# A change to a kernel

A Trainium2 kernel in raw Bass. Each change is traced through the code before it is run; then its result is given, and at the end why.

## The inputs

From the reference program:

~~~python
kernel_name = 'mk_macaron_d2_jaxref_r8_04b47e'
~~~

The reference program's inputs, by name, type and shape:

~~~text
L0_attn_x: float32 [8, 1024, 128]
L0_attn_W_in: float32 [128, 512]
L0_attn_conv_w: float32 [256, 1, 4]
L0_attn_W_x: float32 [256, 32]
L0_attn_W_dt: float32 [16, 256]
L0_attn_b_dt: float32 [256]
L0_attn_W_Bp: float32 [16, 256]
L0_attn_D_param: float32 [256]
L0_attn_W_out: float32 [256, 128]
L0_ffn_ln_w: float32 [128]
L0_ffn_Wg: float32 [128, 8]
L0_ffn_bg: float32 [8]
L0_ffn_W1a: float32 [8, 128, 512]
L0_ffn_b1a: float32 [8, 512]
L0_ffn_W1b: float32 [8, 128, 512]
L0_ffn_b1b: float32 [8, 512]
L0_ffn_W2: float32 [8, 512, 128]
L0_ffn_b2: float32 [8, 128]
L1_attn_in_proj_w: float32 [512, 128]
L1_attn_conv_w: float32 [256, 1, 4]
L1_attn_conv_b: float32 [256]
L1_attn_x_proj_w: float32 [192, 64]
L1_attn_dt_proj_w: float32 [256, 16]
L1_attn_dt_proj_b: float32 [256]
L1_attn_A_log: float32 [256, 16]
L1_attn_Dskip: float32 [256]
L1_attn_out_proj_w: float32 [128, 256]
L1_ffn_router_w: float32 [8, 128]
L1_ffn_w1: float32 [8, 128, 512]
L1_ffn_w2: float32 [8, 512, 128]
~~~

## The kernel

This version passes the check below. Parts that the changes do not touch are left out, as marked.

~~~python
import numpy as np
import concourse.bass as bass
from concourse import mybir
from contextlib import ExitStack, contextmanager
F32 = mybir.dt.float32
BF16 = mybir.dt.bfloat16
I32 = mybir.dt.int32
ALU = mybir.AluOpType
ACT = mybir.ActivationFunctionType
AX = mybir.AxisListType
P = 128
D = 128
SEQS = 8
SEQ = 1024
# ... lines 15 to 23 left out
LN_EPS = 1e-5
RMS_EPS = float(np.finfo(np.float32).eps)
GRP = 4
NG = NT // GRP
INNER = 256
HALVES = INNER // P
CONV = 4
def wait(eng, sem, value):
    if isinstance(value, int) and value <= 0:
        return
    eng.wait_ge(sem, value)
# ... lines 35 to 46 left out
def at(t, size=1):
    return slice(t * size, (t + 1) * size) if isinstance(t, int) else bass.ds(t * size, size)
# ... lines 49 to 59 left out
    before = nc.snapshot_sems()
# ... lines 61 to 108 left out
def row_statistics(nc, c, tag, mean, rstd, rms, loads):
    with ExitStack() as ctx:
        stats = ctx.enter_context(nc.sbuf_tensor(f"{tag}_stats", [P, NT, 6], F32))
        var = ctx.enter_context(nc.sbuf_tensor(f"{tag}_var", [P, NT], F32))
        dif = ctx.enter_context(nc.sbuf_tensor(f"{tag}_dif", [P, NT], F32))
# ... lines 114 to 143 left out
def moe(nc, c, tag, gated, w, gather):
# ... lines 145 to 148 left out
    with ExitStack() as ctx:
        def sb(name, shape, dt=F32):
            return ctx.enter_context(nc.sbuf_tensor(f"{tag}_{name}", shape, dt))
        def sem(name):
            return nc.alloc_semaphore(f"{tag}_{name}")
        packs = sb("packs", [P, E, PACK])
        gate_w = sb("gate_w", [D, E])
        rstd = sb("rstd", [P, NT])
        mean = sb("mean", [P, NT])
        weight, get_i = c.weight, c.get_i
# ... lines 159 to 179 left out
        with ExitStack() as rc:
            def rsb(name, shape, dt=F32):
                return rc.enter_context(nc.sbuf_tensor(f"{tag}_{name}", shape, dt))
# ... lines 183 to 203 left out
            keep = rsb("keep", [P, NT])
# ... lines 205 to 218 left out
            def rsem(name):
                return nc.alloc_semaphore(f"{tag}_{name}")
# ... lines 221 to 375 left out
                def turn(g, slot):
                    pe.wait_ge(xs_ready, g * GRP + GRP)
                    wait(pe, copied, g - 1)
                    for k in range(GRP):
                        ins = nc.tensor.transpose(tps[slot % 2][:, at(k, P)], xs[:, slot, k, :], c.ident[:, :])
                    ins.then_inc(transposed, 1)
# ... lines 382 to 475 left out
        with ExitStack() as rc:
            def rsb(name, shape, dt=F32):
                return rc.enter_context(nc.sbuf_tensor(f"{tag}_{name}", shape, dt))
            def bank(name):
                return rc.enter_context(nc.psum_tensor(f"{tag}_{name}", [P, 2, BLK], F32))
            def rsem(name):
                return nc.alloc_semaphore(f"{tag}_{name}")
            rows = rsb("rows", [P, 2, 2, D])
# ... lines 484 to 506 left out
            y_ready = rsem("y_ready")
# ... lines 508 to 527 left out
                def turn(b, slot):
                    pe.wait_ge(rows_loaded[slot], fills(b) * 32 + 32)
                    wait(pe, rowsT_ready, b)
                    for r in range(2):
                        ins = nc.tensor.transpose(T_ps[:, r, 0:P], rows[:, slot, r, :], c.ident[:, :])
                    ins.then_inc(rows_used, 1)
# ... lines 534 to 679 left out
        with ExitStack() as rc:
# ... lines 681 to 701 left out
            def _(dve):
                def fill(g, slot):
                    wait(dve, gathered[slot], (g // 2) * per)
                    for k in range(2):
                        nc.vector.tensor_copy(stage_i[:, slot, k, :], get_i[k][:, at(g, GRP)]).then_inc(index_staged, 1)
                def add(g, slot, last=False):
# ... lines 708 to 710 left out
                    for k in range(2):
# ... lines 712 to 716 left out
                        if k == 0:
                            dve.wait_ge(added, g * 2 * GRP + GRP)
# ... lines 719 to 726 left out
class Combined:
    TILES = SEQ // P
    LINKS = 7
    def __init__(self, nc, c, tag, sb, got):
        self.nc, self.c, self.got = nc, c, got
        self.mean = sb("mean", [P, NT])
        self.rstd = sb("rstd", [P, NT])
        self.index = sb("got_index", [P, 2, self.TILES], I32)
        self.stats = sb("stats", [P, self.TILES, 6])
# ... lines 736 to 738 left out
        def sem(name):
            return nc.alloc_semaphore(f"{tag}_{name}")
        self.index_staged, self.begun, self.gathered = sem("index_staged"), sem("get_begun"), sem("gathered")
        self.added, self.stat_step, self.link_step = sem("added"), sem("stat_step"), sem("stat_link")
        self.var_ready, self.root_ready, self.summed = sem("var_ready"), sem("root_ready"), sem("summed")
    def gather(self, pool, s):
        nc, n = self.nc, self.TILES
        wait(pool, self.added, s * 2 * n)
        for k in range(2):
            nc.gpsimd.tensor_copy(self.index[:, k, :], self.c.get_i[k][:, at(s, n)]).then_inc(self.index_staged, 1)
        pool.wait_ge(self.index_staged, s * 2 + 2)
        pool.sem_inc(self.begun, 1)
        for j in range(n):
            for k in range(2):
                pool.indirect_dma_start(self.got[:, k, j, :], None, self.c.rows_out,
                                        bass.IndirectOffsetOnAxis(self.index[:, k, j:j + 1], 0)
                                        ).then_inc(self.gathered, 16)
# ... lines 756 to 758 left out
    def add(self, dve, s):
        nc, c, n = self.nc, self.c, self.TILES
        dve.wait_ge(self.gathered, s * (2 * n * 16) + 2 * n * 16)
        for k in range(2):
            for j in range(n):
                t = s * n + j
                nc.vector.scalar_tensor_tensor(
                    out=c.x[:, at(t), :], in0=self.got[:, k, j, :].unsqueeze(1), scalar=c.weight[k][:, at(t)],
                    in1=c.x[:, at(t), :], op0=ALU.mult, op1=ALU.add).then_inc(self.added, 1)
            dve.wait_ge(self.added, s * 2 * n + (k + 1) * n)
        dve.sem_inc(self.summed, 1)
        for j in range(n):
            nc.vector.bn_stats(self.stats[:, j:j + 1, :], c.x[:, at(s * n + j), :]).then_inc(self.stat_step, 1)
        dve.wait_ge(self.stat_step, s * n + n)
        stats, dif, var, mean = self.stats, self.dif[:, :], self.var[:, :], self.mean[:, at(s, n)]
        self.link(dve, s, 0, nc.vector.tensor_tensor(dif, stats[:, :, 1], stats[:, :, 4], ALU.subtract))
        self.link(dve, s, 1, nc.vector.tensor_tensor(dif, dif, dif, ALU.mult))
        self.link(dve, s, 2, nc.vector.tensor_tensor(var, stats[:, :, 2], stats[:, :, 5], ALU.add))
        self.link(dve, s, 3, nc.vector.tensor_scalar(dif, dif, 0.25, LN_EPS, ALU.mult, ALU.add))
        nc.vector.scalar_tensor_tensor(out=var, in0=var, scalar=1.0 / D, in1=dif,
                                       op0=ALU.mult, op1=ALU.add).then_inc(self.var_ready, 1)
        self.link(dve, s, 4, nc.vector.tensor_tensor(mean, stats[:, :, 1], stats[:, :, 4], ALU.add))
        self.link(dve, s, 5, nc.vector.tensor_scalar(mean, mean, 0.5, None, ALU.mult))
    def take_root(self, act, s):
        act.wait_ge(self.var_ready, s + 1)
        self.nc.scalar.activation(self.root[:, :], self.var[:, :], ACT.Sqrt).then_inc(self.root_ready, 1)
    def invert(self, dve, s):
        dve.wait_ge(self.root_ready, s + 1)
        self.link(dve, s, 6, self.nc.vector.reciprocal(self.rstd[:, at(s, self.TILES)], self.root[:, :]))
# ... lines 788 to 812 stand in the diff
        z = [sb(f"z{i}", [P, HALVES, SEQ]) for i in range(2)]
        xp = sb("xp", [PAIR, SEQ])
# ... lines 815 to 924 stand in the diff
                    use = Use("out", s, g)
                    use.fill(pe)
                    for j in range(GRP):
                        for h in range(HALVES):
# ... lines 929 to 1055 stand in the diff
                    nc.vector.tensor_tensor_scan(y[:, h, :], keep[:, h, :], ub[:, h, :], 0.0,
# ... lines 1057 to 1090 stand in the diff
    TILES = SEQ // P
    ALLN = HALVES * NS
    PAIR = 2 * NS
    RING = 3
    STEPS = SEQS * ALLN
    with ExitStack() as ctx:
        def sb(name, shape, dt=F32):
            return ctx.enter_context(nc.sbuf_tensor(f"{tag}_{name}", shape, dt))
        def sem(name):
            return nc.alloc_semaphore(f"{tag}_{name}")
        def ps(name, width):
            return ctx.enter_context(nc.psum_tensor(f"{tag}_{name}", [P, width], F32))
        bc_rows = nc.dram_tensor(f"{tag}_bc_rows", [2, HALVES, 2, 2, NS, SEQ], F32, kind="Internal").ap()
        w_z = sb("w_z", [D, INNER])
        w_conv = sb("w_conv", [D, CONV, INNER])
        w_out = sb("w_out", [P, HALVES, D])
        w_xd = sb("w_xd", [P, HALVES, 3, 2, NS])
        w_dt = sb("w_dt", [PAIR, HALVES, P])
        d_skip = sb("d_skip", [P, HALVES])
        dt_b = sb("dt_b", [P, HALVES])
# ... lines 1111 to 1113 left out
        got = sb("got", [P, 2, TILES, D])
        index = sb("index", [P, 2, TILES], I32)
        stats = sb("stats", [P, TILES, 6])
        moments = sb("moments", [P, TILES, 2])
        rstd = sb("rstd", [P, TILES])
        spread = sb("spread", [P, TILES])
        minus_half = sb("minus_half", [P, TILES])
        shift = sb("shift", [P, TILES])
        xn = sb("xn", [P, TILES, D])
        xnT = sb("xnT", [D, CONV - 1 + SEQ])
# ... lines 1124 to 1131 left out
        taps = e[:, :, :].rearrange("p h t -> p (h t)")[:, 0:CONV * INNER].rearrange("p (k i) -> p k i", k=CONV)
# ... lines 1133 to 1139 left out
        banks = [ps(f"bank{i}", 512) for i in range(2)]
        loaded, cleared, conv_taps, decay_ready = sem("loaded"), sem("cleared"), sem("conv_taps"), sem("decay_ready")
        index_staged, gathered, added, stat_done = sem("index_staged"), sem("gathered"), sem("added"), sem("stat_done")
        moments_done, norm_step, xn_ready, abs_done = sem("moments_done"), sem("norm_step"), sem("xn_ready"), sem("abs_done")
        spread_ready, u_ready, z_ready = sem("spread_ready"), sem("u_ready"), sem("z_ready")
        bc_stored, soft_act, soft_pool = sem("bc_stored"), sem("soft_act"), sem("soft_pool")
        B_loaded = [sem(f"B_loaded{i}") for i in range(RING)]
        C_loaded = [sem(f"C_loaded{i}") for i in range(RING)]
        dA_ready, dBu_ready, scanned, prod_ready = sem("dA_ready"), sem("dBu_ready"), sem("scanned"), sem("prod_ready")
        prod_used, y_ready, y_gated = sem("prod_used"), sem("y_ready"), sem("y_gated")
        full = [sem(f"bank{i}_full") for i in range(2)]
        free = [sem(f"bank{i}_free") for i in range(2)]
        order = []
# ... lines 1153 to 1164 left out
        place = {key: i for i, key in enumerate(order)}
        class Use:
# ... lines 1167 to 1170 left out
            def fill(self, eng):
                wait(eng, self.free, self.before)
            def read(self, eng):
                eng.wait_ge(self.full, self.before + 1)
            def taken(self, eng):
                eng.wait_ge(self.free, self.before + 1)
        def windows(step, slot, step_last=False):
# ... lines 1178 to 1186 left out
        LOADS = 16 * (4 + 4 + 2 * 2 * HALVES)
        block = ctx.enter_context(nc.Block())
        @block.sync
        def _(sp):
            def load(dst, src, **kw):
                sp.dma_start(dst, src, **kw).then_inc(loaded, 16)
# ... lines 1193 to 1256 left out
            def gather(t, i):
                k, j = i // TILES, i % TILES
                if t > 0:
                    Use("sum", t - 1, 3).read(pool)
                pool.indirect_dma_start(got[:, k, j, :], None, c.rows_out,
                                        bass.IndirectOffsetOnAxis(index[:, k, j:j + 1], 0)).then_inc(gathered, 16)
            def take_root(t):
                pool.wait_ge(spread_ready, t * 2 + 2)
                nc.gpsimd.tensor_tensor(rstd[:, :], spread[:, :], minus_half[:, :], ALU.pow).then_inc(norm_step, 1)
                pool.wait_ge(norm_step, t * 2 + 1)
                nc.gpsimd.tensor_tensor(shift[:, :], shift[:, :], rstd[:, :], ALU.mult).then_inc(norm_step, 1)
# ... lines 1268 to 1284 left out
            def gate(s, h):
                pool.wait_ge(y_ready, s * HALVES + h + 1)
                pool.wait_ge(z_ready, s + 1)
                nc.gpsimd.tensor_tensor(y[:, h, :], y[:, h, :], z[:, h, :], ALU.mult).then_inc(y_gated, 1)
# ... lines 1289 to 1351 left out
            def turn_rows(t, g):
                use = Use("turned", t, g)
                pe.wait_ge(xn_ready, t * TILES + (g + 1) * GRP)
                use.fill(pe)
                for k in range(GRP):
                    ins = nc.tensor.transpose(use.ps[:, at(k, P)], xn[:, g * GRP + k, :], c.ident[:, :])
                ins.then_inc(use.full, 1)
# ... lines 1359 to 1426 left out
            def normalise(t):
                act.wait_ge(norm_step, t * 2 + 2)
                if t > 0:
                    Use("turned", t - 1, 1).read(act)
                for j in range(TILES):
                    nc.scalar.activation(xn[:, j:j + 1, :], c.x[:, at(t * TILES + j), :], ACT.Identity,
                                         scale=rstd[:, j:j + 1], bias=shift[:, j:j + 1]).then_inc(xn_ready, 1)
            def rows_turned(t, g):
                use = Use("turned", t, g)
                use.read(act)
                nc.scalar.copy(xnT[:, CONV - 1 + g * 512:CONV - 1 + (g + 1) * 512], use.ps[:, :]).then_inc(use.free, 1)
            def convolved(t, k):
                use = Use("conv", t, k)
                use.read(act)
                wait(act, y_ready, (t - 1) * HALVES)
                nc.scalar.activation(u[t % 2][:, k // HC, at(k % HC, 512)], use.ps[:, :], ACT.Identity,
                                     bias=conv_b[:, k // HC:k // HC + 1]).then_inc(use.free, 1)
# ... lines 1444 to 1528 left out
        def _(dve):
# ... lines 1530 to 1538 left out
            def statistics(t):
                dve.wait_ge(added, (t + 1) * 4)
                for j in range(TILES):
                    nc.vector.bn_stats(stats[:, j:j + 1, :], c.x[:, at(t * TILES + j), :]).then_inc(stat_done, 1)
# ... lines 1543 to 1550 left out
            def add_out(s, g):
                use = Use("out", s, g)
                use.read(dve)
                rows = at(s * 2 + g, GRP)
                nc.vector.tensor_tensor(c.x[:, rows, :], c.x[:, rows, :],
                                        use.ps[:, :].rearrange("p (j d) -> p j d", j=GRP), ALU.add).then_inc(use.free, 1)
# ... lines 1557 to 1563 left out
            def step(q):
# ... lines 1565 to 1567 left out
                nc.vector.tensor_tensor_scan(dA[q % 2][:, :], dA[q % 2][:, :], dBu[q % RING][:, :], 0.0,
                                             ALU.mult, ALU.add).then_inc(scanned, 1)
                if n == 0 and q > 0:
                    finish((q - 1) // ALLN, half_of(q - 1)[0])
                dve.wait_ge(scanned, q + 1)
# ... lines 1573 to 1588 left out
            dve.wait_ge(loaded, LOADS)
            for tap in range(CONV):
                nc.vector.tensor_tensor(w_conv[:, tap, :], w_u, taps[:, tap, :], ALU.mult).then_inc(conv_taps, 1)
            windows(step, slot)
def store_result(nc, c, out):
    with ExitStack() as ctx:
# ... lines 1595 to 1598 left out
        def _(sp):
            for q in range(4):
                sp.dma_start(o_v[:, at(q, NT // 4), :], c.x[:, at(q, NT // 4), :]).then_inc(stored, 16)
            sp.wait_ge(stored, 64)
def program(nc, a, out, stages=range(6)):
    with ExitStack() as ctx:
        def sb(name, shape, dt=F32):
            return ctx.enter_context(nc.sbuf_tensor(name, shape, dt))
        c = Core()
        c.x = sb("x_res", [P, NT, D])
        c.ident = sb("ident", [P, P])
        c.before = sb("before", [P, P], BF16)
        c.ones_bf = sb("ones_bf", [P, P], BF16)
        c.ones_f = sb("ones_f", [P, NT])
        c.weight = [sb(f"weight{k}", [P, NT]) for k in range(2)]
        c.get_i = [sb(f"get{k}", [P, NT], I32) for k in range(2)]
# ... lines 1615 to 1617 left out
        c.low = sb("low", [P, P])
# ... lines 1619 to 1621 left out
        c.rows_out = nc.dram_tensor("rows_out", [ROWS, D], F32, kind="Internal").ap()
        load_and_constants(nc, c, a["L0_attn_x"])
        def moe0(tag, gather):
# ... lines 1625 to 1628 left out
                 "b1a": a["L0_ffn_b1a"], "b1b": a["L0_ffn_b1b"], "b2": a["L0_ffn_b2"],
                 "n_loads": 2 + FC + 2 * FC + 1}
            moe(nc, c, tag, True, w, gather)
        def moe1(tag, gather):
            w = {"gate": a["L1_ffn_router_w"].rearrange("e d -> d e"),
                 "up": [(a["L1_ffn_w1"].rearrange("e d f -> d e f"), 0, F)],
                 "down": [a["L1_ffn_w2"][:, at(k, P), :].rearrange("e f d -> f e d") for k in range(FC)],
                 "n_loads": 1 + FC}
# ... lines 1637 to 1643 stand in the diff
            selective_scan(nc, c, tag, {
                "w_in": a["in_proj_T"], "w_out": a["out_proj_T"], "taps": a["conv_taps"],
                "conv_b": a["L1_attn_conv_b"], "d_skip": a["L1_attn_Dskip"], "dt_b": a["L1_attn_dt_proj_b"],
                "a_log": a["L1_attn_A_log"], "w_x": a["x_proj_T"], "w_dt": a["dt_proj_T"]})
        steps = [lambda: moe0("m0", False), lambda: scan0("s0"), lambda: moe0("m1", True),
                 lambda: moe1("m2", False), lambda: scan1("s1"), lambda: moe1("m3", True)]
        for s in stages:
            with layer_semaphores(nc):
                steps[s]()
        store_result(nc, c, out)
def laid_out(inputs):
    a = {k: np.ascontiguousarray(v) for k, v in inputs.items()}
    def by_turns(v):
        return np.ascontiguousarray(v.reshape(-1, HALVES, 2, P // 2, v.shape[-1]).transpose(0, 1, 3, 2, 4)).reshape(v.shape)
    a["in_proj_T"] = np.ascontiguousarray(by_turns(a["L1_attn_in_proj_w"]).T)
    a["out_proj_T"] = by_turns(np.ascontiguousarray(a["L1_attn_out_proj_w"].T))
    for name in ("L1_attn_conv_b", "L1_attn_Dskip", "L1_attn_dt_proj_b"):
# ... lines 1661 to 1666 stand in the diff
                 "L1_attn_conv_w"):
        del a[name]
    return a
def kernel(**inputs):
    import concourse.bacc as bacc
    from concourse.bass_utils import run_bass_kernel_spmd
    nc = bacc.Bacc("TRN2", target_bir_lowering=False, num_devices=1)
    arrays = laid_out(inputs)
    aps = {k: nc.dram_tensor(f"in_{k}", v.shape, mybir.dt.from_np(v.dtype), kind="ExternalInput").ap()
           for k, v in arrays.items()}
    out = nc.dram_tensor("out_x", (SEQS, SEQ, D), F32, kind="ExternalOutput").ap()
# ... lines 1678 to 1680 left out
~~~

## The check

Each version is built for the chip and then run in the instruction-level simulator with its race detector on. The run must end, and the outputs must be finite and agree with the reference within bounds. A version can fail by a data race, a semaphore race, a deadlock, NaN or inf, wrong values, a read of memory that it has not written, or a refusal by the build. The simulator fills memory that was never written with NaN and refuses most reads of bytes that still belong to an earlier tile.

## Change 1, to the kernel above

~~~diff
--- before.py
+++ after.py
@@ -788,25 +788,36 @@
 def gated_scan(nc, c, tag, w):
     NS = 16
     HC = SEQ // 512
+    TILES = SEQ // P
     PAIR = 2 * NS
+    BANKS = 8
+    ON_PE = (0,)
+    ON_DVE = tuple(m for m in range(HALVES) if m not in ON_PE)
     with ExitStack() as ctx:
         def sb(name, shape, dt=F32):
             return ctx.enter_context(nc.sbuf_tensor(f"{tag}_{name}", shape, dt))
         def sem(name):
             return nc.alloc_semaphore(f"{tag}_{name}")
-        got = sb("got", [P, 2, SEQ // P, D])
-        combined = Combined(nc, c, tag, sb, got)
-        mean, rstd = combined.mean, combined.rstd
         w_in = sb("w_in", [D, 2 * INNER])
+        w_conv = sb("w_conv", [D, CONV, INNER])
+        tap_rows = sb("tap_rows", [D, CONV, INNER])
+        taps = sb("taps", [P, HALVES, CONV])
         w_out = sb("w_out", [P, HALVES, D])
         w_x = sb("w_x", [P, HALVES, PAIR])
         w_dt = sb("w_dt", [PAIR, INNER])
         w_b = sb("w_b", [PAIR, INNER])
-        taps = sb("taps", [P, HALVES, CONV])
         d_skip = sb("d_skip", [P, HALVES])
         dt_b = sb("dt_b", [P, HALVES])
-        xn = sb("xn", [P, SEQ // P, D])
-        xnT = sb("xnT", [D, SEQ])
+        minus_half = sb("minus_half", [P, TILES])
+        got = sb("got", [P, 2, TILES, D])
+        index = sb("index", [P, 2, TILES], I32)
+        stats = sb("stats", [P, TILES, 6])
+        moments = sb("moments", [P, TILES, 2])
+        spread = sb("spread", [P, TILES])
+        rstd = sb("rstd", [P, TILES])
+        shift = sb("shift", [P, TILES])
+        xn = sb("xn", [P, TILES, D])
+        xnT = sb("xnT", [D, CONV - 1 + SEQ])
         xpad = sb("xpad", [P, HALVES, CONV - 1 + SEQ])
         conv = sb("conv", [P, HALVES, SEQ])
         u = [sb(f"u{i}", [P, HALVES, SEQ]) for i in range(2)]
@@ -815,110 +826,99 @@
         keep = sb("keep", [P, HALVES, SEQ])
         ub = sb("ub", [P, HALVES, SEQ])
         y = sb("y", [P, HALVES, SEQ])
-        loaded, cleared = sem("loaded"), sem("cleared")
-        xn_ready, xpad_ready, conv_step, conv_ready = sem("xn_ready"), sem("xpad_ready"), sem("conv_step"), sem("conv_ready")
-        u_ready, exp_ready, log_ready, soft_step = sem("u_ready"), sem("exp_ready"), sem("log_ready"), sem("soft_step")
-        scanned, y_ready, y_gated = sem("scanned"), sem("y_ready"), sem("y_gated")
-        ROLES = {"turned": (1, 2), "proj": (2, 4 * HC), "low": (1, HC), "wide": (2, 2 * HALVES * HC), "out": (2, 2)}
-        ps = {r: [ctx.enter_context(nc.psum_tensor(f"{tag}_{r}{i}", [P, 512], F32)) for i in range(n)]
-              for r, (n, _) in ROLES.items()}
-        full = {r: [sem(f"{r}{i}_full") for i in range(n)] for r, (n, _) in ROLES.items()}
-        free = {r: [sem(f"{r}{i}_free") for i in range(n)] for r, (n, _) in ROLES.items()}
+        banks = [ctx.enter_context(nc.psum_tensor(f"{tag}_bank{i}", [P, 512], F32)) for i in range(BANKS)]
+        full = [sem(f"bank{i}_full") for i in range(BANKS)]
+        free = [sem(f"bank{i}_free") for i in range(BANKS)]
+        loaded, cleared, conv_taps = sem("loaded"), sem("cleared"), sem("conv_taps")
+        index_staged, gathered, added, stat_done = sem("index_staged"), sem("gathered"), sem("added"), sem("stat_done")
+        moments_done, spread_ready, norm_step, xn_ready = (
+            sem("moments_done"), sem("spread_ready"), sem("norm_step"), sem("xn_ready"))
+        xpad_ready, conv_step, u_ready = sem("xpad_ready"), sem("conv_step"), sem("u_ready")
+        exp_ready, log_ready, clamped, scanned = sem("exp_ready"), sem("log_ready"), sem("clamped"), sem("scanned")
+        y_ready, y_gated = sem("y_ready"), sem("y_gated")
+        def has(s):
+            return 0 <= s < SEQS
+        order = []
+        for v in range(-3, SEQS + 1):
+            for s, uses in ((v - 1, (("out", 2),)), (v + 1, (("in", HALVES * HC), ("z", HALVES * HC))), (v + 2, (("turned", 2),)),
+                            (v + 1, (("low", HC), ("wide", 2 * HALVES * HC))), (v + 3, (("sum", 4),))):
+                if has(s):
+                    order += [(role, s, k) for role, n in uses for k in range(n)]
+        place = {key: i for i, key in enumerate(order)}
         class Use:
             def __init__(self, role, s, k):
-                n, uses = ROLES[role]
-                self.before = s * (uses // n) + k // n
-                self.ps, self.full, self.free = ps[role][k % n], full[role][k % n], free[role][k % n]
-            def fill(self, pe):
-                wait(pe, self.free, self.before)
+                i = place[role, s, k]
+                self.before = i // BANKS
+                self.ps, self.full, self.free = banks[i % BANKS], full[i % BANKS], free[i % BANKS]
+            def fill(self, eng):
+                wait(eng, self.free, self.before)
             def read(self, eng):
                 eng.wait_ge(self.full, self.before + 1)
             def taken(self, eng):
                 eng.wait_ge(self.free, self.before + 1)
-        def turns(eng, turn):
-            turn(0, 0, True, False)
-            turn(1, 1, False, False)
-            with eng.Fori(1, (SEQS - 2) // 2) as i:
-                turn(i * 2, 0, False, False)
-                turn(i * 2 + 1, 1, False, False)
-            turn(SEQS - 2, 0, False, False)
-            turn(SEQS - 1, 1, False, True)
-        def has(s):
-            return not isinstance(s, int) or s < SEQS
+        in_order = [(m, cc) for m in ON_DVE + ON_PE for cc in range(HC)]
+        LOADS = 10 * 16
         block = ctx.enter_context(nc.Block())
-        LOADS = 8 * 16
         @block.sync
         def _(sp):
             def load(dst, src, **kw):
                 sp.dma_start(dst, src, **kw).then_inc(loaded, 16)
             load(w_in[:, :], w["w_in"])
+            load(tap_rows[:, :, :], w["taps"].rearrange("(a k) i -> a k i", a=1).to_broadcast([P, CONV, INNER]))
+            load(taps[:, :, :], w["conv_w"].rearrange("(h p) o k -> p h (o k)", p=P))
             load(w_out[:, :, :], w["w_out"].rearrange("(h p) d -> p h d", p=P))
-            load(taps[:, :, :], w["conv_w"].rearrange("(h p) o k -> p h (o k)", p=P))
             load(d_skip[:, :], w["d_skip"].rearrange("(h p) -> p h", p=P), allow_slow_non_contiguous=True)
             load(dt_b[:, :], w["dt_b"].rearrange("(h p) -> p h", p=P), allow_slow_non_contiguous=True)
-            load(w_x[:, :, :], w["w_x"].rearrange("(h p) r -> p h r", p=P))
-            sp.wait_ge(cleared, 3)
+            load(w_x[:, 0, :], w["w_x"][0:P, :])
+            load(w_x[:, 1, :], w["w_x"][P:2 * P, :])
+            sp.wait_ge(cleared, 5)
             load(w_dt[0:NS, :], w["w_dt"])
             load(w_b[NS:PAIR, :], w["w_b"])
+            sp.wait_ge(loaded, LOADS)
         @block.gpsimd
         def _(pool):
             nc.gpsimd.memset(xpad[:, :, 0:CONV - 1], 0.0).then_inc(cleared, 1)
+            nc.gpsimd.memset(xnT[:, 0:CONV - 1], 0.0).then_inc(cleared, 1)
+            nc.gpsimd.memset(minus_half[:, :], -0.5).then_inc(cleared, 1)
             nc.gpsimd.memset(w_b[:, :], 0.0).then_inc(cleared, 1)
             nc.gpsimd.memset(w_dt[:, :], 0.0).then_inc(cleared, 1)
-            def gate(s, slot):
-                for h in range(HALVES):
-                    pool.wait_ge(y_ready, s * HALVES + h + 1)
-                    if h == 0:
-                        for k in range(2 * HC, 4 * HC):
-                            Use("proj", s, k).taken(pool)
-                    nc.gpsimd.tensor_tensor(y[:, h, :], y[:, h, :], z[slot][:, h, :], ALU.mult).then_inc(y_gated, 1)
-            def turn(s, slot, first, last):
-                if not first:
-                    gate(s - 1, 1 - slot)
-                if has(s + 2):
-                    combined.gather(pool, s + 2)
-            combined.gather(pool, 0)
-            combined.gather(pool, 1)
-            turns(pool, turn)
-            gate(SEQS - 1, 1)
+            def gather(t, part):
+                if part == 0:
+                    wait(pool, gathered, t * 2 * TILES * 16)
+                    for k in range(2):
+                        nc.gpsimd.tensor_copy(index[:, k, :], c.get_i[k][:, at(t, TILES)]).then_inc(index_staged, 1)
+                    pool.wait_ge(index_staged, t * 2 + 2)
+                    if t > 0:
+                        for k in range(4):
+                            Use("sum", t - 1, k).read(pool)
+                for j in range(2 * part, 2 * part + 2):
+                    for k in range(2):
+                        pool.indirect_dma_start(got[:, k, j, :], None, c.rows_out,
+                                                bass.IndirectOffsetOnAxis(index[:, k, j:j + 1], 0)).then_inc(gathered, 16)
+            def take_root(t):
+                pool.wait_ge(spread_ready, t * 2 + 2)
+                nc.gpsimd.tensor_tensor(rstd[:, :], spread[:, :], minus_half[:, :], ALU.pow).then_inc(norm_step, 1)
+                pool.wait_ge(norm_step, t * 2 + 1)
+                nc.gpsimd.tensor_tensor(shift[:, :], shift[:, :], rstd[:, :], ALU.mult).then_inc(norm_step, 1)
+            def gate(s, h):
+                pool.wait_ge(y_ready, s * HALVES + h + 1)
+                for k in range(HALVES * HC):
+                    Use("z", s, k).taken(pool)
+                nc.gpsimd.tensor_tensor(y[:, h, :], y[:, h, :], z[s % 2][:, h, :], ALU.mult).then_inc(y_gated, 1)
+            pool.wait_ge(cleared, 5)
+            for v in range(-3, SEQS + 1):
+                for part in range(4):
+                    if has(v + 3):
+                        gather(v + 3, part)
+                    if has(v + 2) and part == 0:
+                        take_root(v + 2)
+                    if has(v) and part >= 2:
+                        gate(v, part - 2)
         @block.tensor
         def _(pe):
             pe.wait_ge(loaded, LOADS)
-            def turn_rows(s):
-                for g in range(2):
-                    pe.wait_ge(xn_ready, s * 8 + (g + 1) * GRP)
-                    use = Use("turned", s, g)
-                    use.fill(pe)
-                    for k in range(GRP):
-                        ins = nc.tensor.transpose(use.ps[:, at(k, P)], xn[:, g * GRP + k, :], c.ident[:, :])
-                    ins.then_inc(use.full, 1)
-            def project_in(s):
-                Use("turned", s, 1).taken(pe)
-                for m in range(2 * HALVES):
-                    for cc in range(HC):
-                        use = Use("proj", s, m * HC + cc)
-                        use.fill(pe)
-                        nc.tensor.matmul(use.ps[:, :], w_in[:, at(m, P)], xnT[:, at(cc, 512)],
-                                         start=True, stop=True).then_inc(use.full, 1)
-            def middle(s, slot):
-                pe.wait_ge(u_ready, s * HALVES + HALVES)
-                for cc in range(HC):
-                    use = Use("low", s, cc)
-                    use.fill(pe)
-                    for h in range(HALVES):
-                        ins = nc.tensor.matmul(use.ps[0:PAIR, :], w_x[:, h, :], u[slot][:, h, at(cc, 512)],
-                                               start=(h == 0), stop=(h == HALVES - 1))
-                    ins.then_inc(use.full, 1)
-                Use("low", s, HC - 1).taken(pe)
-                k = 0
-                for wt in (w_dt, w_b):
-                    for h in range(HALVES):
-                        for cc in range(HC):
-                            use = Use("wide", s, k)
-                            k += 1
-                            use.fill(pe)
-                            nc.tensor.matmul(use.ps[:, :], wt[:, at(h, P)], xp[:, at(cc, 512)],
-                                             start=True, stop=True).then_inc(use.full, 1)
+            pe.wait_ge(cleared, 5)
+            pe.wait_ge(conv_taps, CONV)
             def project_out(s):
                 pe.wait_ge(y_gated, s * HALVES + HALVES)
                 for g in range(2):
@@ -929,127 +929,188 @@
                             ins = nc.tensor.matmul(use.ps[:, at(j, P)], y[:, h, at(g * GRP + j, P)], w_out[:, h, :],
                                                    start=(h == 0), stop=(h == HALVES - 1))
                     ins.then_inc(use.full, 1)
-            def turn(s, slot, first, last):
-                if not last:
-                    turn_rows(s + 1)
-                middle(s, slot)
-                if not last:
-                    project_in(s + 1)
-                if not first:
-                    project_out(s - 1)
-            turn_rows(0)
-            project_in(0)
-            turns(pe, turn)
-            project_out(SEQS - 1)
+            def project_in(t):
+                for g in range(2):
+                    Use("turned", t, g).taken(pe)
+                for k, (m, cc) in enumerate(in_order):
+                    use = Use("in", t, k)
+                    use.fill(pe)
+                    if m in ON_PE:
+                        for tap in range(CONV):
+                            ins = nc.tensor.matmul(use.ps[:, :], w_conv[:, tap, at(m, P)],
+                                                   xnT[:, cc * 512 + tap:cc * 512 + tap + 512],
+                                                   start=(tap == 0), stop=(tap == CONV - 1))
+                    else:
+                        ins = nc.tensor.matmul(use.ps[:, :], w_in[:, at(m, P)],
+                                               xnT[:, CONV - 1 + cc * 512:CONV - 1 + (cc + 1) * 512], start=True, stop=True)
+                    ins.then_inc(use.full, 1)
+                for k in range(HALVES * HC):
+                    use = Use("z", t, k)
+                    use.fill(pe)
+                    nc.tensor.matmul(use.ps[:, :], w_in[:, at(HALVES + k // HC, P)],
+                                     xnT[:, CONV - 1 + k % HC * 512:CONV - 1 + (k % HC + 1) * 512],
+                                     start=True, stop=True).then_inc(use.full, 1)
+            def turn_rows(t):
+                for g in range(2):
+                    use = Use("turned", t, g)
+                    pe.wait_ge(xn_ready, t * TILES + (g + 1) * GRP)
+                    use.fill(pe)
+                    for k in range(GRP):
+                        ins = nc.tensor.transpose(use.ps[:, at(k, P)], xn[:, g * GRP + k, :], c.ident[:, :])
+                    ins.then_inc(use.full, 1)
+            def project_low(t):
+                pe.wait_ge(u_ready, t * HALVES + HALVES)
+                for cc in range(HC):
+                    use = Use("low", t, cc)
+                    use.fill(pe)
+                    for h in range(HALVES):
+                        ins = nc.tensor.matmul(use.ps[0:PAIR, :], w_x[:, h, :], u[t % 2][:, h, at(cc, 512)],
+                                               start=(h == 0), stop=(h == HALVES - 1))
+                    ins.then_inc(use.full, 1)
+            def project_wide(t):
+                for cc in range(HC):
+                    Use("low", t, cc).taken(pe)
+                for k in range(2 * HALVES * HC):
+                    use = Use("wide", t, k)
+                    use.fill(pe)
+                    nc.tensor.matmul(use.ps[:, :], (w_dt, w_b)[k // (HALVES * HC)][:, at(k // HC % HALVES, P)],
+                                     xp[:, at(k % HC, 512)], start=True, stop=True).then_inc(use.full, 1)
+            for v in range(-3, SEQS + 1):
+                if has(v - 1):
+                    project_out(v - 1)
+                if has(v + 1):
+                    project_in(v + 1)
+                if has(v + 2):
+                    turn_rows(v + 2)
+                if has(v + 1):
+                    project_low(v + 1)
+                    project_wide(v + 1)
         @block.scalar
         def _(act):
             act.wait_ge(loaded, LOADS)
-            act.wait_ge(cleared, 1)
-            def rows_turned(s):
-                for g in range(2):
-                    use = Use("turned", s, g)
-                    use.read(act)
-                    if g == 0 and not (isinstance(s, int) and s == 0):
-                        Use("proj", s - 1, 4 * HC - 1).read(act)
-                        Use("proj", s - 1, 4 * HC - 2).read(act)
-                    nc.scalar.copy(xnT[:, at(g, 512)], use.ps[:, :]).then_inc(use.free, 1)
-            def projected(s, slot):
-                wait(act, conv_ready, s * HALVES)
-                wait(act, u_ready, s * HALVES)
-                for m in range(HALVES):
-                    for cc in range(HC):
-                        use = Use("proj", s, m * HC + cc)
-                        use.read(act)
-                        nc.scalar.copy(xpad[:, m, CONV - 1 + cc * 512:CONV - 1 + (cc + 1) * 512], use.ps[:, :]).then_inc(xpad_ready, 1)
-                        nc.scalar.activation(conv[:, m, at(cc, 512)], use.ps[:, :], ACT.Copy,
-                                             scale=taps[:, m, CONV - 1:CONV]).then_inc(use.free, 1)
-                wait(act, y_gated, (s - 1) * HALVES)
-                for m in range(HALVES):
-                    for cc in range(HC):
-                        use = Use("proj", s, (HALVES + m) * HC + cc)
-                        use.read(act)
-                        nc.scalar.activation(z[slot][:, m, at(cc, 512)], use.ps[:, :], ACT.Silu).then_inc(use.free, 1)
-                wait(act, y_ready, (s - 1) * HALVES)
-                for m in range(HALVES):
-                    act.wait_ge(conv_ready, s * HALVES + m + 1)
-                    nc.scalar.activation(u[slot][:, m, :], conv[:, m, :], ACT.Silu).then_inc(u_ready, 1)
-            def middle(s):
-                for cc in range(HC):
-                    use = Use("low", s, cc)
-                    use.read(act)
-                    if cc == 0 and not (isinstance(s, int) and s == 0):
-                        for k in (2 * HALVES * HC - 2, 2 * HALVES * HC - 1):
-                            Use("wide", s - 1, k).read(act)
-                    nc.scalar.copy(xp[:, at(cc, 512)], use.ps[0:PAIR, :]).then_inc(use.free, 1)
+            act.wait_ge(cleared, 5)
+            def keep_of(s):
                 for k in (HALVES * HC - 2, HALVES * HC - 1):
                     Use("wide", s, k).taken(act)
                 nc.scalar.activation(keep[:, :, :], keep[:, :, :], ACT.Exp).then_inc(exp_ready, 1)
                 act.wait_ge(exp_ready, s + 1)
                 nc.scalar.activation(keep[:, :, :], keep[:, :, :], ACT.Ln, bias=1.0).then_inc(log_ready, 1)
-            def turn(s, slot, first, last):
-                if not last:
-                    rows_turned(s + 1)
-                middle(s)
-                if not last:
-                    projected(s + 1, 1 - slot)
-                if has(s + 2):
-                    combined.take_root(act, s + 2)
-            combined.take_root(act, 0)
-            rows_turned(0)
-            combined.take_root(act, 1)
-            projected(0, 0)
-            turns(act, turn)
+            def normalise(t):
+                act.wait_ge(norm_step, t * 2 + 2)
+                if t > 0:
+                    Use("turned", t - 1, 1).read(act)
+                for j in range(TILES):
+                    nc.scalar.activation(xn[:, j:j + 1, :], c.x[:, at(t * TILES + j), :], ACT.Identity,
+                                         scale=rstd[:, j:j + 1], bias=shift[:, j:j + 1]).then_inc(xn_ready, 1)
+            def projected(t):
+                wait(act, y_ready, (t - 2) * HALVES + HALVES)
+                for k, (m, cc) in enumerate(in_order):
+                    use = Use("in", t, k)
+                    use.read(act)
+                    if m in ON_PE:
+                        nc.scalar.activation(u[t % 2][:, m, at(cc, 512)], use.ps[:, :], ACT.Silu).then_inc(use.free, 1)
+                    else:
+                        wait(act, conv_step, t * len(ON_DVE) * (CONV - 1))
+                        nc.scalar.copy(xpad[:, m, CONV - 1 + cc * 512:CONV - 1 + (cc + 1) * 512], use.ps[:, :]).then_inc(xpad_ready, 1)
+                        wait(act, u_ready, t * HALVES)
+                        nc.scalar.activation(conv[:, m, at(cc, 512)], use.ps[:, :], ACT.Copy,
+                                             scale=taps[:, m, CONV - 1:CONV]).then_inc(use.free, 1)
+                for k, (m, cc) in enumerate(in_order):
+                    if m in ON_PE:
+                        Use("in", t, k).taken(act)
+                act.sem_inc(u_ready, len(ON_PE))
+            def gates(t):
+                wait(act, y_gated, (t - 2) * HALVES + HALVES)
+                for k in range(HALVES * HC):
+                    use = Use("z", t, k)
+                    use.read(act)
+                    nc.scalar.activation(z[t % 2][:, k // HC, at(k % HC, 512)], use.ps[:, :], ACT.Silu).then_inc(use.free, 1)
+            def convolved(t):
+                for i, m in enumerate(ON_DVE):
+                    act.wait_ge(conv_step, (t * len(ON_DVE) + i + 1) * (CONV - 1))
+                    nc.scalar.activation(u[t % 2][:, m, :], conv[:, m, :], ACT.Silu).then_inc(u_ready, 1)
+            def rows_turned(t):
+                for g in range(2):
+                    use = Use("turned", t, g)
+                    use.read(act)
+                    nc.scalar.copy(xnT[:, CONV - 1 + g * 512:CONV - 1 + (g + 1) * 512], use.ps[:, :]).then_inc(use.free, 1)
+            def scaled_rows(t):
+                act.wait_ge(gathered, (t + 1) * 2 * TILES * 16)
+                for i in range(4):
+                    k, g = i % 2, i // 2
+                    use = Use("sum", t, i)
+                    use.fill(act)
+                    for j in range(GRP):
+                        row = t * TILES + g * GRP + j
+                        ins = nc.scalar.activation(use.ps[:, at(j, P)], got[:, k, g * GRP + j, :], ACT.Copy,
+                                                   scale=c.weight[k][:, at(row)])
+                    ins.then_inc(use.full, 1)
+            def low_copied(t):
+                if t > 0:
+                    for k in range(BANKS):
+                        Use("wide", t - 1, k).read(act)
+                for cc in range(HC):
+                    use = Use("low", t, cc)
+                    use.read(act)
+                    nc.scalar.copy(xp[:, at(cc, 512)], use.ps[0:PAIR, :]).then_inc(use.free, 1)
+            for v in range(-3, SEQS + 1):
+                if has(v):
+                    keep_of(v)
+                if has(v + 2):
+                    normalise(v + 2)
+                if has(v + 1):
+                    projected(v + 1)
+                    convolved(v + 1)
+                    gates(v + 1)
+                if has(v + 2):
+                    rows_turned(v + 2)
+                if has(v + 1):
+                    low_copied(v + 1)
+                if has(v + 3):
+                    scaled_rows(v + 3)
         @block.vector
         def _(dve):
             dve.wait_ge(loaded, LOADS)
-            def normalise(s):
-                combined.invert(dve, s)
-                if not (isinstance(s, int) and s == 0):
-                    Use("turned", s - 1, 1).read(dve)
-                for j in range(SEQ // P):
-                    t = s * (SEQ // P) + j
-                    nc.vector.tensor_scalar(xn[:, j:j + 1, :], c.x[:, at(t), :], mean[:, at(t)], rstd[:, at(t)],
-                                            ALU.subtract, ALU.mult).then_inc(xn_ready, 1)
-            def convolve(s):
-                for m in range(HALVES):
-                    for cc in range(HC):
-                        Use("proj", s, m * HC + cc).taken(dve)
-                    dve.wait_ge(xpad_ready, s * HALVES * HC + (m + 1) * HC)
-                    for k in range(CONV - 2, -1, -1):
-                        ins = nc.vector.scalar_tensor_tensor(out=conv[:, m, :], in0=xpad[:, m, k:k + SEQ],
-                                                             scalar=taps[:, m, k:k + 1], in1=conv[:, m, :],
-                                                             op0=ALU.mult, op1=ALU.add)
-                        if k > 0:
-                            ins.then_inc(conv_step, 1)
-                            dve.wait_ge(conv_step, s * 4 + m * 2 + (CONV - 1 - k))
-                    ins.then_inc(conv_ready, 1)
-            def middle(s, slot):
-                wait(dve, scanned, s * HALVES)
-                k = 0
-                for h in range(HALVES):
-                    for cc in range(HC):
-                        use = Use("wide", s, k)
-                        k += 1
-                        use.read(dve)
-                        nc.vector.tensor_scalar(keep[:, h, at(cc, 512)], use.ps[:, :], dt_b[:, h:h + 1], 20.0,
-                                                ALU.add, ALU.min).then_inc(use.free, 1)
-                for h in range(HALVES):
-                    for cc in range(HC):
-                        use = Use("wide", s, k)
-                        k += 1
-                        use.read(dve)
-                        nc.vector.tensor_tensor(ub[:, h, at(cc, 512)], use.ps[:, :], u[slot][:, h, at(cc, 512)],
-                                                ALU.mult).then_inc(use.free, 1)
-            def scan(s, slot):
-                for k in (2 * HALVES * HC - 2, 2 * HALVES * HC - 1):
-                    Use("wide", s, k).taken(dve)
+            for tap in range(CONV):
+                nc.vector.tensor_tensor(w_conv[:, tap, :], w_in[:, 0:INNER], tap_rows[:, tap, :], ALU.mult).then_inc(conv_taps, 1)
+            def add_out(s):
+                for g in range(2):
+                    use = Use("out", s, g)
+                    use.read(dve)
+                    rows = at(s * 2 + g, GRP)
+                    nc.vector.tensor_tensor(c.x[:, rows, :], c.x[:, rows, :],
+                                            use.ps[:, :].rearrange("p (j d) -> p j d", j=GRP), ALU.add).then_inc(use.free, 1)
+            def statistics(t):
+                dve.wait_ge(added, (t + 1) * 4)
+                for j in range(TILES):
+                    nc.vector.bn_stats(stats[:, j:j + 1, :], c.x[:, at(t * TILES + j), :]).then_inc(stat_done, 1)
+                dve.wait_ge(stat_done, (t + 1) * TILES)
+                for j in range(TILES):
+                    nc.vector.bn_aggr(moments[:, j, :], stats[:, j, :]).then_inc(moments_done, 1)
+                dve.wait_ge(moments_done, (t + 1) * TILES)
+                wait(dve, xn_ready, t * TILES)
+                nc.vector.tensor_scalar(spread[:, :], moments[:, :, 1], LN_EPS, None, ALU.add).then_inc(spread_ready, 1)
+                nc.vector.tensor_scalar(shift[:, :], moments[:, :, 0], -1.0, None, ALU.mult).then_inc(spread_ready, 1)
+            def convolve(t):
+                for i, m in enumerate(ON_DVE):
+                    for k, (half, cc) in enumerate(in_order):
+                        if half == m:
+                            Use("in", t, k).taken(dve)
+                    done = (t * len(ON_DVE) + i) * (CONV - 1)
+                    for step in range(CONV - 1):
+                        k = CONV - 2 - step
+                        wait(dve, conv_step, done + step)
+                        nc.vector.scalar_tensor_tensor(out=conv[:, m, :], in0=xpad[:, m, k:k + SEQ],
+                                                       scalar=taps[:, m, k:k + 1], in1=conv[:, m, :],
+                                                       op0=ALU.mult, op1=ALU.add).then_inc(conv_step, 1)
+            def scan(s):
                 dve.wait_ge(log_ready, s + 1)
-                nc.vector.tensor_scalar(keep[:, :, :], keep[:, :, :], -1.0, 1.0, ALU.mult, ALU.add).then_inc(soft_step, 1)
-                dve.wait_ge(soft_step, s * 2 + 1)
+                nc.vector.tensor_scalar(keep[:, :, :], keep[:, :, :], -1.0, 1.0, ALU.mult, ALU.add).then_inc(clamped, 1)
+                dve.wait_ge(clamped, s * 2 + 1)
                 nc.vector.tensor_scalar(keep[:, :, :], keep[:, :, :], 0.0, float(np.float32(1) - np.float32(1e-4)),
-                                        ALU.max, ALU.min).then_inc(soft_step, 1)
-                dve.wait_ge(soft_step, s * 2 + 2)
-                if not (isinstance(s, int) and s == 0):
+                                        ALU.max, ALU.min).then_inc(clamped, 1)
+                dve.wait_ge(clamped, s * 2 + 2)
+                if s > 0:
                     for g in range(2):
                         Use("out", s - 1, g).read(dve)
                 for h in range(HALVES):
@@ -1057,34 +1118,43 @@
                                                  ALU.mult, ALU.add).then_inc(scanned, 1)
                 for h in range(HALVES):
                     dve.wait_ge(scanned, s * HALVES + h + 1)
-                    nc.vector.scalar_tensor_tensor(out=y[:, h, :], in0=u[slot][:, h, :], scalar=d_skip[:, h:h + 1],
+                    nc.vector.scalar_tensor_tensor(out=y[:, h, :], in0=u[s % 2][:, h, :], scalar=d_skip[:, h:h + 1],
                                                    in1=y[:, h, :], op0=ALU.mult, op1=ALU.add).then_inc(y_ready, 1)
-            def add_out(s):
-                for g in range(2):
-                    use = Use("out", s, g)
+            def combine(t):
+                for k in range(4):
+                    use = Use("sum", t, k)
                     use.read(dve)
-                    t = s * 2 + g
-                    nc.vector.tensor_tensor(c.x[:, at(t, GRP), :], c.x[:, at(t, GRP), :],
-                                            use.ps[:, :].rearrange("p (j d) -> p j d", j=GRP), ALU.add).then_inc(use.free, 1)
-            def turn(s, slot, first, last):
-                if not last:
-                    normalise(s + 1)
-                if not first:
-                    scan(s - 1, 1 - slot)
-                middle(s, slot)
-                if not last:
-                    convolve(s + 1)
-                if not first:
-                    add_out(s - 1)
-                if has(s + 2):
-                    combined.add(dve, s + 2)
-            combined.add(dve, 0)
-            normalise(0)
-            combined.add(dve, 1)
-            convolve(0)
-            turns(dve, turn)
-            scan(SEQS - 1, 1)
-            add_out(SEQS - 1)
+                    wait(dve, added, t * 4 + k)
+                    rows = at(t * 2 + k // 2, GRP)
+                    nc.vector.tensor_tensor(c.x[:, rows, :], c.x[:, rows, :],
+                                            use.ps[:, :].rearrange("p (j d) -> p j d", j=GRP), ALU.add).then_inc(added, 1)
+                    dve.wait_ge(added, t * 4 + k + 1)
+                    dve.sem_inc(use.free, 1)
+            def widened(t):
+                wait(dve, scanned, t * HALVES)
+                for k in range(2 * HALVES * HC):
+                    h, cc = k // HC % HALVES, k % HC
+                    use = Use("wide", t, k)
+                    use.read(dve)
+                    if k < HALVES * HC:
+                        nc.vector.tensor_scalar(keep[:, h, at(cc, 512)], use.ps[:, :], dt_b[:, h:h + 1], 20.0,
+                                                ALU.add, ALU.min).then_inc(use.free, 1)
+                    else:
+                        nc.vector.tensor_tensor(ub[:, h, at(cc, 512)], use.ps[:, :], u[t % 2][:, h, at(cc, 512)],
+                                                ALU.mult).then_inc(use.free, 1)
+            for v in range(-3, SEQS + 1):
+                if has(v - 1):
+                    add_out(v - 1)
+                if has(v + 2):
+                    statistics(v + 2)
+                if has(v + 1):
+                    convolve(v + 1)
+                if has(v):
+                    scan(v)
+                if has(v + 1):
+                    widened(v + 1)
+                if has(v + 3):
+                    combine(v + 3)
 def selective_scan(nc, c, tag, w):
     NS = 16
     HC = SEQ // 512
@@ -1637,7 +1707,7 @@
             moe(nc, c, tag, False, w, gather)
         def scan0(tag):
             gated_scan(nc, c, tag, {
-                "w_in": a["L0_attn_W_in"], "w_out": a["L0_attn_W_out"], "conv_w": a["L0_attn_conv_w"],
+                "w_in": a["L0_attn_W_in"], "w_out": a["L0_attn_W_out"], "conv_w": a["L0_attn_conv_w"], "taps": a["conv_taps0"],
                 "d_skip": a["L0_attn_D_param"], "dt_b": a["L0_attn_b_dt"], "w_x": a["L0_attn_W_x"],
                 "w_dt": a["L0_attn_W_dt"], "w_b": a["L0_attn_W_Bp"]})
         def scan1(tag):
@@ -1661,6 +1731,7 @@
         a[name] = by_turns(a[name].reshape(INNER, 1)).reshape(INNER)
     a["L1_attn_A_log"] = by_turns(a["L1_attn_A_log"])
     a["conv_taps"] = np.ascontiguousarray(by_turns(a["L1_attn_conv_w"][:, 0, :]).T)
+    a["conv_taps0"] = np.ascontiguousarray(a["L0_attn_conv_w"][:, 0, :].T)
     a["x_proj_T"] = np.ascontiguousarray(a["L1_attn_x_proj_w"].reshape(4, 48, 64).transpose(2, 0, 1))
     a["dt_proj_T"] = np.ascontiguousarray(a["L1_attn_dt_proj_w"].reshape(4, 64, 16).transpose(2, 0, 1))
     for name in ("L1_attn_in_proj_w", "L1_attn_out_proj_w", "L1_attn_x_proj_w", "L1_attn_dt_proj_w",
~~~

### Trace

1. Hunks in order.
 - Allocation: `got`, `index`, `stats`, `moments`, `spread`, `rstd`, `shift`, `minus_half`, `w_conv`, `tap_rows` replace `Combined`; `xnT` becomes [128, 1027].
 - PSUM: five role pools become eight shared `banks` with one `full`/`free` pair each; `order`/`place` number the uses.
 - sync: ten loads, `cleared` 5. Pool: five memsets, `gather` in four parts, `take_root`, `gate`.
 - PE: half 0 convolves through `w_conv`. ACT: `normalise`, `projected`, `scaled_rows` into PSUM.
 - DVE: `w_conv`, `statistics`, `convolve` on half 1 only, `combine`, and `scan` with a wait removed.
 - Host: new `conv_taps0`, passed as `taps`.

2. Loads and clears. The calls are `w_in`, `tap_rows`, `taps`, `w_out`, `d_skip`, `dt_b`, two of `w_x`, `w_dt`, `w_b`: ten, so `LOADS = 10 * 16` is met. Five memsets match `cleared` 5. The `w_dt`/`w_b` loads follow `sp.wait_ge(cleared, 5)`, so DVE's wait on `LOADS` also covers the memset of `xpad`. `conv_taps0` is [4, 256], broadcast to [128, 4, 256], the shape of `tap_rows`.

3. Space. Scan buffers: weights about 13.6 KB, `got`/`xn`/`xnT` about 16.4 KB, `xpad`/`conv` about 16.4 KB, `u`/`z` 32.8 KB, `xp`/`keep`/`ub`/`y` about 28.7 KB; `c.x` adds 32.8 KB. That is near 142 KB of about 208 KiB. PSUM is eight banks of 2 KiB, as before (1+2+1+2+2).

4. Convolution values. `xnT` has three zero columns; tap k reads `xnT[:, cc*512+tap : ...+512]`, which is x[t+k-3], equal to `xpad[:, m, k:k+SEQ]`. The weight is `w_in[:, 0:INNER]` times tap k per channel, and four matmuls accumulate with `start=(tap == 0)`. Half 1 keeps the old DVE route. PE waits `conv_taps` 4. The value agrees.

5. Bank order against engine order. A full round v holds out 0-1, in 2-5, z 6-9, turned 10-11, low 12-13, wide 14-21, sum 22-25. PE runs `project_out`, `project_in`, `turn_rows`, `project_low`, `project_wide`: the same order. Each fill needs the use eight places back: in0/in1 need wide6/7 of the last round, in2/in3 and z0/z1 need its sums, z2/z3 need out0/out1 (freed by `add_out` at the head of DVE's round), turned needs in0/in1, low needs in2/in3, wide needs z, turned, low, and sum needs wide0-3. Every one is freed earlier in the consumer's queue.

6. First rounds. v=-3: sum(0) at places 0-3. v=-2: turned(0) at 4-5, sum(1) at 6-9; sum(1) k=2 goes to bank 0 and waits `free` 1 from `combine(0)`. v=-1: in(0) 10-13, with in0 needing place 2, freed by combine(0). Last rounds: v=6 has out(5), in(7), z(7), low(7), wide(7); low0 needs in0, wide0 needs in2, wide6 needs low0, all freed by ACT. v=8 has out(7) only.

7. Can engines wait in a ring? In middle round v, pool's `take_root(v+2)` needs `statistics(v+2)`, which needs `added` from `combine(v+2)` in round v-1. `normalise(v+2)` then feeds `turn_rows(v+2)`. ACT's `convolved(v+1)` needs `convolve(v+1)`, which DVE reaches before `scan(v)`. Gather part 3 of v+3 sits behind `gate(v, 0)`, needing `scan(v)`; `scaled_rows(v+3)` is ACT's last item and `combine(v+3)` DVE's last, after `scan(v)`. `keep_of(v)`, which `scan(v)` needs, is ACT's first. No ring.

8. Shared semaphores. `full` of one bank is raised by PE for one use and ACT for another. Does that let the wrong increment satisfy a wait? A filler waits `free >= before`, raised only after the former use was read, so increments are chained. `u_ready` gets `act.sem_inc(u_ready, 1)` after both `Use("in", t, k).taken(act)` waits, then one from `convolved`: two per t. PE passes 2t+2 in `project_low(t)` before `project_in(t+1)` can lead to more.

9. Removed wait: `scan` no longer has `Use("wide", s, k).taken(dve)` before reading `ub`, written by DVE itself. Is the read stale? The Trainium skill's Vector engine page says a following op can read stale data and that one intervening op or a semaphore removes it. Here two `clamped` instructions come after `widened(s)`, each followed by `dve.wait_ge(clamped, ...)`. VectorE is a strict FIFO queue on that skill's PSUM page, and the old wait, which took only the last two of four `ub` writes, rested on the same order. At s=7, with no statistics or convolve between, the `clamped` waits still stand.

10. Removed `xpad_ready` wait: `convolve` waits only `taken` for in k=0,1. That `free` comes from the ACT activation into `conv`, queued after the `xpad` copy of the same bank, and ScalarE is strict FIFO, so the copy has landed. Overwriting `xpad` waits `conv_step` 3t; overwriting `conv` waits `u_ready` 2t.

11. Reuse of the other buffers. `got`: gather(t) waits all four sum(t-1) `full`, raised after ACT's reads. `index`: waits `gathered` 256t. `spread`/`shift`: wait `xn_ready` 8t, behind which pool's reads lie. `xn`: waits turned(t-1, 1) `full`. `xnT`: ACT writes after turned(t) `full`, which PE raises behind `project_in(t-1)`. `u[t%2]`: ACT waits `y_ready` 2(t-2)+2, and in(t) `full` lies behind `project_low(t-2)`. `z`: waits `y_gated` of t-2. `xp`: waits all eight wide(t-1) `full`, with `BANKS` equal to the eight wide uses. `keep`/`ub`: wait `scanned` 2t. `y`: waits out(s-1) `full`.

12. `combine`. Sum i holds expert i%2, group i//2; DVE adds it to rows `at(t * 2 + k // 2, GRP)`, waits its own `added`, then frees the bank. The k=1 add waits the k=0 write. `statistics` waits `(t + 1) * 4`. ACT writing fp32 to PSUM is legal, and a later matmul there uses `start=True`. `add_out(s)` touches rows of another sequence.

13. Arithmetic. `spread` = variance + eps, power -0.5; `shift` = -mean·rstd; Identity with scale and bias gives (x-mean)·rstd. The clamping chain is unchanged.

14. Weighing. The riskiest new reads are `ub` in `scan` after its own-engine wait went, closed by `dve.wait_ge(clamped, s * 2 + 2)` and FIFO order, and the shared bank counters, closed by `wait(eng, self.free, self.before)`. No fault remains on the printed lines, and the forecast is a pass.

Verdict before the run: it passes the check (chance of passing: 83 in 100).

### Result

The version passed the check. It also gave the right result on a Trainium2 chip.

## Why change 1 passed

A near version deadlocked:

~~~text
DeadlockException: Deadlock detected!
simulate(): machine quiescent with 37 timeline(s) still parked — deadlock:
  core 0 I-2720: parked on SemWait { wait: SyncWait { sync_type: semaphore, id: 127, ant_name: Some("s0_spread_ready"), wait_mode: sem_ge_imm, wait_value: Some(6), wait_reg: None }, receive_overhead_ns: 35 }
  core 0 I-3164: parked on SemWait { wait: SyncWait { sync_type: semaphore, id: 115, ant_name: Some("s0_bank4_free"), wait_mode: sem_ge_imm, wait_value: Some(3), wait_reg: None }, receive_overhead_ns: 29 }
[cut]
~~~

From that version to this one:

~~~diff
--- before.py
+++ after.py
@@ -842,5 +842,5 @@
         for v in range(-3, SEQS + 1):
             for s, uses in ((v - 1, (("out", 2),)), (v + 1, (("in", HALVES * HC), ("z", HALVES * HC))), (v + 2, (("turned", 2),)),
-                            (v + 3, (("sum", 4),)), (v + 1, (("low", HC), ("wide", 2 * HALVES * HC)))):
+                            (v + 1, (("low", HC), ("wide", 2 * HALVES * HC))), (v + 3, (("sum", 4),))):
                 if has(s):
                     order += [(role, s, k) for role, n in uses for k in range(n)]
~~~

Eight banks serve all uses in `order`, so each fill waits for the use eight places earlier. The riskiest place is the end of a round: on the vector queue `widened(v + 1)` comes before `combine(v + 3)`, so no wide fill may need a bank that `combine(v + 3)` frees. The tuple ending `(v + 1, (("low", HC), ("wide", 2 * HALVES * HC))), (v + 3, (("sum", 4),))` keeps this: wide takes banks left by z, turned and low, and sum takes those of the first four wide uses, freed by `widened`.

The near version put sum ahead of low and wide. In round v=-1 its sum(2) then holds places 20 to 23, low(0) 24 to 25 and wide(0) 26 to 33. The third wide use, place 28, falls on bank 4 with `before` 3, which is the printed `s0_bank4_free` >= 3, likely the tensor engine's fill. The missing increment belongs to the first use of sum(2), place 20, freed by `combine(2)`, which is queued behind `widened(0)`, which needs that same wide use. `s0_spread_ready` >= 6 is likely `take_root(2)`, waiting for a `statistics(2)` that the vector engine never reaches.

The rule comes from the code: the instruction that frees the displaced use must not stand on its engine's queue behind one that needs the fill.

The trace in hindsight. Step 5 decided it: it set the bank order against the engines' order and found that "sum needs wide0-3", and wide needs z, turned and low. Recounted with 26 uses a round, every dependence listed is right; only that out0 and out1 need wide4 and wide5 of the round before was left unsaid. Step 6's places for the first rounds also hold, and step 7 names `combine(v+3)` as the vector engine's last item, the fact that breaks the near order. One aside is false: step 9 says that the old wait took only the last two of four `ub` writes and rested on queue order. With two wide banks of four uses each, it asked for `free` >= 4s + 4 on both banks, and that count includes the increments of all four `ub` writes. The step's conclusion still stands on the `clamped` waits. The pass settles for the simulator the doubts over the removed waits in steps 9 and 10, and the right chip result agrees with them.

To carry over. When separate PSUM pools are merged into one rotating set of banks, list for every fill the use it displaces, and check that the instruction freeing that use does not stand on its engine's queue behind one that needs the fill.
